# A change to a kernel

A Trainium2 kernel in raw Bass. Each change is traced through the code before it is run; then its result is given, and at the end why.

## The inputs

From the reference program:

~~~python
kernel_name = 'mk_cond_resid_d1_seqx_r2_cf21ce'
_drawn_inputs = setup_inputs
def setup_inputs(seed: int=0):
    np.random.seed(seed)
    _w = jnp.asarray
    def _rec_inputs():
        import jax
        import jax.numpy as jnp
        _rk = jax.random.key(seed)
        x = -0.0003929 + 0.9999 * jax.random.normal(jax.random.fold_in(_rk, 1), (32, 512, 512), jnp.float32)
        _lenS = 512 - jax.random.randint(jax.random.fold_in(_rk, 7), (32,), 0, max(1, 512 // 4) + 1, jnp.int32)
        _lenS2 = 512 - jax.random.randint(jax.random.fold_in(_rk, 8), (32,), 0, max(1, 512 // 4) + 1, jnp.int32)
        fside_Bx1x1024x16_0 = 0.00222621 + 0.99962 * jax.random.normal(jax.random.fold_in(_rk, 11), (32, 1, 512, 16), jnp.float32)
        cond_1024 = -0.00745576 + 0.997402 * jax.random.normal(jax.random.fold_in(_rk, 12), (32, 512), jnp.float32)
        return (x, fside_Bx1x1024x16_0, cond_1024)
    x, fside_Bx1x1024x16_0, cond_1024 = _rec_inputs()
    def _L0_cond_setup():
        import jax, jax.numpy as jnp
        import numpy as np
        B, F_, IN, OUT, R = (32, 256, 512, 512, 16)
        key = jax.random.key(seed)
        ks = jax.random.split(key, 6)
        x = jax.random.normal(ks[0], (B, F_, IN), dtype=jnp.float32)
        u = jax.random.normal(ks[1], (B, 1, OUT, R), dtype=jnp.float32)
        v = jax.random.normal(ks[2], (B, 1, IN, R), dtype=jnp.float32)
        b = jax.random.normal(ks[3], (B, 1, OUT), dtype=jnp.float32)
        lim = 1.0 / np.sqrt(IN)
        W = jax.random.uniform(ks[4], (OUT, IN), minval=-lim, maxval=lim, dtype=jnp.float32)
        fc_bias = jax.random.uniform(ks[5], (OUT,), minval=-lim, maxval=lim, dtype=jnp.float32)
        return {'x': x, 'u': u, 'v': v, 'b': b, 'W': W, 'fc_bias': fc_bias}
    _L0_cond_all = _L0_cond_setup()
    _L0_cond_in = {k: v for k, v in _L0_cond_all.items() if k in ('W', 'fc_bias')}
    del _L0_cond_all
    return {'x': x, 'fside_Bx1x1024x16_0': fside_Bx1x1024x16_0, 'cond_1024': cond_1024, 'L0_cond_W': _L0_cond_in['W'], 'L0_cond_fc_bias': _L0_cond_in['fc_bias']}
def setup_inputs(seed=0):
    import zlib
    import numpy as np
    out = dict(_drawn_inputs(seed))
    spreads = {}
    factors = {'fside_Bx1x1024x16_0': 8.0, 'L0_cond_fc_bias': 3.98}
    for name, (base, spread) in spreads.items():
        noise = np.random.default_rng([zlib.crc32(name.encode()), seed]).standard_normal(out[name].shape)
        drawn = base * np.exp(spread * noise) if base else spread * noise
        out[name] = jnp.asarray(drawn.astype(out[name].dtype))
    for name, factor in factors.items():
        out[name] = (out[name] * factor).astype(out[name].dtype)
    return out
~~~

## The kernel

This version passes the check below.

~~~python
from contextlib import ExitStack
import concourse.bass as bass
from concourse import mybir
P = 128
UNROLL = 4
def cond_residual_kernel(nc, x_t, w_t, factors, cond, fc_bias, out_t):
    fp32 = mybir.dt.float32
    fp32r = mybir.dt.float32r
    ALU = mybir.AluOpType
    ACT = mybir.ActivationFunctionType
    BATCHES, FEATURES, ROWS = x_t.shape
    CHUNKS = FEATURES // P
    GROUPS = BATCHES // UNROLL
    RANK = factors.shape[0] // UNROLL
    UPDATE_SCALE = 1.0 / (FEATURES * RANK)
    X_SLOTS = UNROLL
    SLOTS = 2
    STACK = 4
    TILES = P // (STACK * RANK)
    STACK_DMAS = 5 * TILES
    HALF = CHUNKS // 2
    PIECEWISE = 2
    WARM_UPS = 5
    ctx = ExitStack()
    with ctx:
        def sb(name, shape, dt):
            return ctx.enter_context(nc.sbuf_tensor(name, shape, dt))
        def ps(name, shape, dt):
            return ctx.enter_context(nc.psum_tensor(name, shape, dt))
        def sem(name):
            return ctx.enter_context(nc.semaphore(name))
        base_w = sb("base_w", [P, CHUNKS, FEATURES], fp32)
        full_w = sb("full_w", [P, CHUNKS, FEATURES], fp32)
        w_high = [sb(f"w_high{s}", [P, CHUNKS, FEATURES], fp32r) for s in range(SLOTS)]
        w_low = [sb(f"w_low{s}", [P, CHUNKS, FEATURES], fp32r) for s in range(SLOTS)]
        x_in = [sb(f"x_in{s}", [P, CHUNKS, ROWS], fp32) for s in range(X_SLOTS)]
        x_high = [sb(f"x_high{s}", [P, CHUNKS, ROWS], fp32r) for s in range(SLOTS)]
        x_low = [sb(f"x_low{s}", [P, CHUNKS, ROWS], fp32r) for s in range(SLOTS)]
        result = [sb(f"result{s}", [P, CHUNKS, ROWS], fp32) for s in range(SLOTS)]
        f_first = sb("f_first", [P, FEATURES], fp32)
        f_parts = sb("f_parts", [UNROLL * RANK, GROUPS, 3, FEATURES], fp32)
        f_stack = [sb(f"f_stack{s}", [P, 2, FEATURES], fp32r) for s in range(SLOTS)]
        cond_sb = sb("cond_sb", [P, BATCHES, CHUNKS], fp32)
        fc_sb = sb("fc_sb", [P, CHUNKS], fp32)
        bias = sb("bias", [P, BATCHES * CHUNKS], fp32)
        idle = sb("idle", [P, ROWS], mybir.dt.bfloat16)
        idle_gelu = sb("idle_gelu", [P, 1], fp32)
        update = ps("update", [P, CHUNKS, FEATURES], fp32)
        y = [ps(f"y{m}", [P, ROWS], fp32) for m in range(CHUNKS)]
        f_first_loaded = sem("f_first_loaded")
        f_loaded = [sem("f_loaded_group0"), sem("f_loaded_rest")]
        bias_loaded = sem("bias_loaded")
        w_loaded = [sem(f"w_loaded{c}") for c in range(CHUNKS)]
        x_first_loaded = [sem(f"x_first_loaded{c}") for c in range(CHUNKS)]
        x_loaded = [sem(f"x_loaded{s}") for s in range(X_SLOTS)]
        f_high_ready = sem("f_high_ready")
        f_low_ready = sem("f_low_ready")
        stacked = [sem(f"stacked{s}") for s in range(SLOTS)]
        bias_ready = sem("bias_ready")
        idle_zeroed = sem("idle_zeroed")
        f_first_zeroed = sem("f_first_zeroed")
        update_ready = sem("update_ready")
        full_w_ready = sem("full_w_ready")
        w_high_ready = sem("w_high_ready")
        w_low_ready = sem("w_low_ready")
        x_high_ready = sem("x_high_ready")
        x_low_ready = sem("x_low_ready")
        y_ready = sem("y_ready")
        gelu_ready = sem("gelu_ready")
        result_ready = sem("result_ready")
        stored = [sem(f"stored{s}") for s in range(SLOTS)]
        def made(b):
            if isinstance(b, int) and b < PIECEWISE:
                return CHUNKS * (b + 1)
            return CHUNKS * PIECEWISE + b - (PIECEWISE - 1)
        def piecewise(t, j):
            return isinstance(t, int) and UNROLL * t + j < PIECEWISE
        def batch_chunks(dram, b, chunks):
            return dram[bass.ds(b, 1)].rearrange("a (p c) f -> p (a c) f", c=CHUNKS)[:, chunks, :]
        def groups(engine, step):
            for j in range(UNROLL):
                step(0, j)
            with engine.Fori(1, GROUPS - 1) as t:
                for j in range(UNROLL):
                    step(t, j)
            for j in range(UNROLL):
                step(GROUPS - 1, j)
        def is_first(t, j):
            return isinstance(t, int) and t == 0 and j == 0
        def is_last(t, j):
            return isinstance(t, int) and t == GROUPS - 1 and j == UNROLL - 1
        def next_batch(t, j):
            return t + (j + 1) // UNROLL, (j + 1) % UNROLL
        block = ctx.enter_context(nc.Block())
        @block.sync
        def _(sp):
            def load_x(t, j):
                sp.dma_start(x_in[j][:, :, :],
                             batch_chunks(x_t, UNROLL * t + j, slice(0, CHUNKS))).then_inc(x_loaded[j], 16)
            def stack_factors(t, j):
                parts = f_parts[j * RANK:(j + 1) * RANK, bass.ds(t, 1), :, :].rearrange("r a h i -> r (a h) i")
                slot = j % SLOTS
                high, low = parts[:, 0:1, :], parts[:, 1:2, :]
                for copy in range(TILES):
                    row = copy * STACK * RANK
                    for g, sides, pair in ((0, slice(0, 2), high.to_broadcast([RANK, 2, FEATURES])),
                                           (1, slice(0, 2), parts[:, 0:2, :]),
                                           (2, slice(0, 1), low), (2, slice(1, 2), high),
                                           (3, slice(0, 2), low.to_broadcast([RANK, 2, FEATURES]))):
                        sp.dma_start(f_stack[slot][row + g * RANK:row + (g + 1) * RANK, sides, :].bitcast(fp32),
                                     pair).then_inc(stacked[slot], 16)
            for c in range(CHUNKS):
                sp.dma_start(base_w[:, c, :], w_t[:, c, :]).then_inc(w_loaded[c], 16)
                if c == 0:
                    sp.wait_ge(f_first_zeroed, 1)
                    sp.dma_start(f_first[0:RANK, :], factors[0:RANK, 0, :]).then_inc(f_first_loaded, 16)
                if c == 1:
                    sp.dma_start(f_parts[:, 0, 2, :], factors[:, 0, :]).then_inc(f_loaded[0], 16)
                sp.dma_start(x_in[0][:, c, :],
                             x_t[0].rearrange("(p c) f -> p c f", c=CHUNKS)[:, c, :]).then_inc(x_first_loaded[c], 16)
            load_x(0, 1)
            sp.dma_start(cond_sb[:, :, :], cond).then_inc(bias_loaded, 16)
            sp.dma_start(fc_sb[:, :], fc_bias).then_inc(bias_loaded, 16)
            sp.wait_ge(f_low_ready, 1)
            stack_factors(0, 1)
            stack_factors(0, 2)
            sp.dma_start(f_parts[:, 1:GROUPS, 2, :], factors[:, 1:GROUPS, :]).then_inc(f_loaded[1], 16)
            for j in range(2, X_SLOTS):
                load_x(0, j)
            def step(t, j):
                b = UNROLL * t + j
                last_group = isinstance(t, int) and t == GROUPS - 1
                if not (last_group and j >= UNROLL - 3):
                    t3, j3 = t + (j + 3) // UNROLL, (j + 3) % UNROLL
                    sp.wait_ge(update_ready, made(b + 1))
                    stack_factors(t3, j3)
                parts = [slice(0, HALF), slice(HALF, CHUNKS)]
                if is_last(t, j):
                    parts[1:] = [slice(m, m + 1) for m in range(HALF, CHUNKS)]
                for n, part in enumerate(parts):
                    sp.wait_ge(result_ready, 2 * b + n + 1)
                    sp.dma_start(batch_chunks(out_t, b, part),
                                 result[j % SLOTS][:, part, :]).then_inc(stored[j % SLOTS], 16)
                if j == 0 and not last_group:
                    sp.wait_ge(f_low_ready, t + 2)
                if not last_group:
                    load_x(t + 1, j)
            groups(sp, step)
            sp.wait_ge(stored[0], 2 * 16 * BATCHES // SLOTS)
            sp.wait_ge(stored[1], 2 * 16 * BATCHES // SLOTS + 16 * (HALF - 1))
        @block.scalar
        def _(act):
            def split_factors(t):
                act.wait_ge(f_loaded[0 if isinstance(t, int) and t == 0 else 1], 16)
                nc.scalar.activation(f_parts[:, bass.ds(t, 1), 0, :].bitcast(fp32r),
                                     f_parts[:, bass.ds(t, 1), 2, :], ACT.Copy).then_inc(f_high_ready, 1)
            def split_x(t, j):
                act.wait_ge(x_loaded[j], 16 * (t + 1) if j else 16 * t)
                b = UNROLL * t + j
                if not (isinstance(t, int) and b < SLOTS):
                    act.wait_ge(y_ready, CHUNKS * (b - 1))
                nc.scalar.activation(x_high[j % SLOTS][:, :, :], x_in[j][:, :, :],
                                     ACT.Copy).then_inc(x_high_ready, 1)
            def split_w(t, j):
                act.wait_ge(full_w_ready, made(UNROLL * t + j))
                nc.scalar.activation(w_high[j % SLOTS][:, :, :], full_w[:, :, :],
                                     ACT.Copy).then_inc(w_high_ready, 1)
            def high_pieces(b, c):
                if b == 0:
                    act.wait_ge(x_first_loaded[c], 16)
                else:
                    act.wait_ge(x_loaded[b], 16)
                nc.scalar.activation(x_high[b][:, c, :], x_in[b][:, c, :], ACT.Copy).then_inc(x_high_ready, 1)
                act.wait_ge(full_w_ready, CHUNKS * b + c + 1)
                nc.scalar.activation(w_high[b][:, c, :], full_w[:, c, :], ACT.Copy).then_inc(w_high_ready, 1)
            act.wait_ge(idle_zeroed, 1)
            nc.scalar.activation(idle_gelu[:, :], idle[:, 0:1], ACT.Gelu)
            for c in range(CHUNKS):
                high_pieces(0, c)
                if c == 0:
                    split_factors(0)
            def step(t, j):
                b = UNROLL * t + j
                last_group = isinstance(t, int) and t == GROUPS - 1
                tn, jn = next_batch(t, j)
                if piecewise(tn, jn):
                    for c in range(CHUNKS // 2):
                        high_pieces(b + 1, c)
                elif not is_last(t, j):
                    split_x(tn, jn)
                    if piecewise(t, j):
                        split_w(tn, jn)
                for m in range(CHUNKS):
                    act.wait_ge(y_ready, CHUNKS * b + m + 1)
                    if m == 0 and not (isinstance(t, int) and b < SLOTS):
                        act.wait_ge(stored[j % SLOTS], 2 * 16 * (UNROLL // SLOTS * t + j // SLOTS))
                    if m == 0 and is_first(t, j):
                        act.wait_ge(bias_ready, 1)
                    nc.scalar.activation(result[j % SLOTS][:, m, :], y[m][:, :], ACT.Gelu,
                                         bias=bias[:, bass.ds(b * CHUNKS + m, 1)]).then_inc(gelu_ready, 1)
                    if m == 0 and not is_last(t, j) and not piecewise(t, j):
                        split_w(tn, jn)
                if piecewise(tn, jn):
                    for c in range(CHUNKS // 2, CHUNKS):
                        high_pieces(b + 1, c)
                if j == 0 and not last_group:
                    split_factors(t + 1)
            groups(act, step)
        @block.vector
        def _(dve):
            def low_part(out, whole, high, ready):
                nc.vector.tensor_tensor(out, whole, high.bitcast(fp32), ALU.subtract).then_inc(ready, 1)
            def full_weights(chunks):
                nc.vector.scalar_tensor_tensor(full_w[:, chunks, :], update[:, chunks, :], UPDATE_SCALE,
                                               base_w[:, chunks, :], ALU.mult, ALU.add).then_inc(full_w_ready, 1)
            def low_factors(t):
                dve.wait_ge(f_high_ready, t + 1)
                low_part(f_parts[:, bass.ds(t, 1), 1, :].bitcast(fp32r), f_parts[:, bass.ds(t, 1), 2, :],
                         f_parts[:, bass.ds(t, 1), 0, :], f_low_ready)
            def pieces(b, c):
                n, one = CHUNKS * b + c + 1, slice(c, c + 1)
                dve.wait_ge(update_ready, n)
                if b == 0:
                    dve.wait_ge(w_loaded[c], 16)
                else:
                    dve.wait_ge(w_high_ready, n - CHUNKS)
                    dve.wait_ge(w_low_ready, n - CHUNKS)
                full_weights(one)
                dve.wait_ge(x_high_ready, n)
                low_part(x_low[b][:, one, :], x_in[b][:, one, :], x_high[b][:, one, :], x_low_ready)
                dve.wait_ge(w_high_ready, n)
                low_part(w_low[b][:, one, :], full_w[:, one, :], w_high[b][:, one, :], w_low_ready)
            nc.vector.memset(f_first[:, :], 0.0).then_inc(f_first_zeroed, 1)
            for c in range(CHUNKS):
                pieces(0, c)
                if c == 0:
                    low_factors(0)
            dve.wait_ge(bias_loaded, 2 * 16)
            nc.vector.tensor_tensor(bias[:, :].rearrange("p (b m) -> p b m", m=CHUNKS), cond_sb[:, :, :],
                                    fc_sb[:, :].rearrange("p (a m) -> p a m", a=1)
                                    .to_broadcast([P, BATCHES, CHUNKS]), ALU.add).then_inc(bias_ready, 1)
            def add_x(t, j, chunks):
                dve.wait_ge(gelu_ready, CHUNKS * (UNROLL * t + j) + chunks.stop)
                part = result[j % SLOTS][:, chunks, :]
                nc.vector.tensor_tensor(part, part, x_in[j][:, chunks, :], ALU.add).then_inc(result_ready, 1)
            def finish_previous(t, j):
                if not is_first(t, j):
                    tp, jp = (t, j - 1) if j else (t - 1, UNROLL - 1)
                    add_x(tp, jp, slice(HALF, CHUNKS))
                if j == 1 and not (isinstance(t, int) and t == GROUPS - 1):
                    low_factors(t + 1)
            def step(t, j):
                b = UNROLL * t + j
                tn, jn = next_batch(t, j)
                slot = jn % SLOTS
                if piecewise(tn, jn):
                    for c in range(CHUNKS):
                        pieces(b + 1, c)
                elif not is_last(t, j):
                    dve.wait_ge(update_ready, made(b + 1))
                    dve.wait_ge(w_high_ready, made(b))
                    dve.wait_ge(w_low_ready, made(b))
                    full_weights(slice(0, CHUNKS))
                if not piecewise(t, j):
                    finish_previous(t, j)
                if not is_last(t, j) and not piecewise(tn, jn):
                    dve.wait_ge(x_high_ready, made(b + 1))
                    low_part(x_low[slot][:, :, :], x_in[jn][:, :, :], x_high[slot][:, :, :], x_low_ready)
                    dve.wait_ge(w_high_ready, made(b + 1))
                    low_part(w_low[slot][:, :, :], full_w[:, :, :], w_high[slot][:, :, :], w_low_ready)
                if piecewise(t, j):
                    finish_previous(t, j)
                add_x(t, j, slice(0, HALF))
            groups(dve, step)
            for m in range(HALF, CHUNKS):
                add_x(GROUPS - 1, UNROLL - 1, slice(m, m + 1))
        @block.gpsimd
        def _(pool):
            nc.gpsimd.memset(idle[:, :], 0.0).then_inc(idle_zeroed, 1)
        @block.tensor
        def _(pe):
            def high_high(slot, m, c):
                nc.tensor.matmul(y[m][:, :], w_high[slot][:, c, m * P:(m + 1) * P], x_high[slot][:, c, :],
                                 start=(c == 0), stop=False)
            def high_low(slot, m, c):
                nc.tensor.matmul(y[m][:, :], w_high[slot][:, c, m * P:(m + 1) * P], x_low[slot][:, c, :],
                                 start=False, stop=False)
            def low_high(slot, m, c):
                mm = nc.tensor.matmul(y[m][:, :], w_low[slot][:, c, m * P:(m + 1) * P], x_high[slot][:, c, :],
                                      start=False, stop=(c == CHUNKS - 1))
                if c == CHUNKS - 1:
                    mm.then_inc(y_ready, 1)
            def piece(b, c):
                n = CHUNKS * b + c + 1
                if c == CHUNKS - 1:
                    pe.wait_ge(x_low_ready, n)
                    pe.wait_ge(w_low_ready, n)
                    for m in range(CHUNKS):
                        high_high(b, m, c)
                        high_low(b, m, c)
                        low_high(b, m, c)
                    return
                pe.wait_ge(x_high_ready, n)
                pe.wait_ge(w_high_ready, n)
                for m in range(CHUNKS):
                    if b > 0 and c == 0:
                        pe.wait_ge(gelu_ready, CHUNKS * (b - 1) + m + 1)
                    high_high(b, m, c)
                pe.wait_ge(x_low_ready, n)
                for m in range(CHUNKS):
                    high_low(b, m, c)
                pe.wait_ge(w_low_ready, n)
                for m in range(CHUNKS):
                    low_high(b, m, c)
            def first_update(c):
                nc.tensor.matmul(update[:, c, :], f_first[:, c * P:(c + 1) * P], f_first[:, :],
                                 start=True, stop=True).then_inc(update_ready, 1)
            def rank_update(t, j):
                slot = j % SLOTS
                b = UNROLL * t + j
                uses = UNROLL // SLOTS * t + (j // SLOTS + 1 if slot else j // SLOTS)
                pe.wait_ge(stacked[slot], 16 * STACK_DMAS * uses)
                pe.wait_ge(full_w_ready, made(b - 1))
                for c in range(CHUNKS):
                    tile = slice(c % TILES * STACK * RANK, (c % TILES + 1) * STACK * RANK)
                    mm = nc.tensor.matmul(update[:, c, :], f_stack[slot][tile, 0, c * P:(c + 1) * P],
                                          f_stack[slot][tile, 1, :], start=True, stop=True)
                    if piecewise(t, j) or c == CHUNKS - 1:
                        mm.then_inc(update_ready, 1)
            pe.wait_ge(idle_zeroed, 1)
            for _ in range(WARM_UPS):
                nc.tensor.matmul(y[0][:, :], idle[:, 0:P], idle[:, :], start=True, stop=True)
            pe.wait_ge(f_first_loaded, 16)
            for c in range(CHUNKS - 1):
                first_update(c)
            for c in range(CHUNKS):
                if c == 1:
                    first_update(CHUNKS - 1)
                if c == CHUNKS // 2:
                    rank_update(0, 1)
                piece(0, c)
            def step(t, j):
                b = UNROLL * t + j
                slot = j % SLOTS
                if is_first(t, j):
                    return
                if piecewise(t, j):
                    for c in range(CHUNKS):
                        if c == CHUNKS // 2:
                            rank_update(*next_batch(t, j))
                        piece(b, c)
                    return
                if not is_last(t, j):
                    rank_update(*next_batch(t, j))
                pe.wait_ge(w_high_ready, made(b))
                pe.wait_ge(x_low_ready, made(b))
                for m in range(CHUNKS):
                    pe.wait_ge(gelu_ready, CHUNKS * (b - 1) + m + 1)
                    for c in range(CHUNKS):
                        high_high(slot, m, c)
                        high_low(slot, m, c)
                    if m == 0:
                        pe.wait_ge(w_low_ready, made(b))
                    for c in range(CHUNKS):
                        low_high(slot, m, c)
            groups(pe, step)
def kernel(x, fside_Bx1x1024x16_0, cond_1024, L0_cond_W, L0_cond_fc_bias):
    import numpy as np
    import concourse.bacc as bacc
    from concourse import mybir as _mybir
    from concourse.bass_utils import run_bass_kernel_spmd
    x = np.asarray(x)
    batches, rows, features = x.shape
    chunks = features // P
    rank = fside_Bx1x1024x16_0.shape[-1]
    x_t = np.ascontiguousarray(x.transpose(0, 2, 1))
    w_t = np.ascontiguousarray(np.asarray(L0_cond_W).reshape(P, chunks, P, chunks).transpose(2, 3, 1, 0)
                               .reshape(P, chunks, features))
    factors = np.asarray(fside_Bx1x1024x16_0).reshape(batches // UNROLL, UNROLL, P, chunks, rank)
    factors = np.ascontiguousarray(factors.transpose(1, 4, 0, 3, 2).reshape(UNROLL * rank, batches // UNROLL, features))
    cond = np.ascontiguousarray(np.asarray(cond_1024).reshape(batches, P, chunks).transpose(1, 0, 2))
    fc_bias = np.ascontiguousarray(np.asarray(L0_cond_fc_bias).reshape(P, chunks))
    nc = bacc.Bacc("TRN2", target_bir_lowering=False, num_devices=1)
    arrays = {"x_t": x_t, "w_t": w_t, "factors": factors, "cond": cond, "fc_bias": fc_bias}
    args = [nc.dram_tensor(name, a.shape, _mybir.dt.from_np(a.dtype), kind="ExternalInput").ap()
            for name, a in arrays.items()]
    out_t = nc.dram_tensor("out_t", x_t.shape, _mybir.dt.float32, kind="ExternalOutput").ap()
    cond_residual_kernel(nc, *args, out_t)
    got = run_bass_kernel_spmd(nc, [arrays], core_ids=[0])
    return np.ascontiguousarray(got.results[0]["out_t"].transpose(0, 2, 1))
~~~

## The check

Each version is built for the chip and then run in the instruction-level simulator with its race detector on. The run must end, and the outputs must be finite and agree with the reference within bounds. A version can fail by a data race, a semaphore race, a deadlock, NaN or inf, wrong values, a read of memory that it has not written, or a refusal by the build. The simulator fills memory that was never written with NaN and refuses most reads of bytes that still belong to an earlier tile.

## Change 1, to the kernel above

~~~diff
--- before.py
+++ after.py
@@ -15,12 +15,13 @@
     UPDATE_SCALE = 1.0 / (FEATURES * RANK)
     X_SLOTS = UNROLL
     SLOTS = 2
-    STACK = 4
-    TILES = P // (STACK * RANK)
+    TILES = 2
+    TILE = P // TILES
     STACK_DMAS = 5 * TILES
     HALF = CHUNKS // 2
     PIECEWISE = 2
     WARM_UPS = 5
+    PHASES = ((0, 1), (2, 3), (1, 0), (3, 2))
     ctx = ExitStack()
     with ctx:
         def sb(name, shape, dt):
@@ -37,7 +38,7 @@
         x_high = [sb(f"x_high{s}", [P, CHUNKS, ROWS], fp32r) for s in range(SLOTS)]
         x_low = [sb(f"x_low{s}", [P, CHUNKS, ROWS], fp32r) for s in range(SLOTS)]
         result = [sb(f"result{s}", [P, CHUNKS, ROWS], fp32) for s in range(SLOTS)]
-        f_first = sb("f_first", [P, FEATURES], fp32)
+        f_first = sb("f_first", [RANK, FEATURES], fp32)
         f_parts = sb("f_parts", [UNROLL * RANK, GROUPS, 3, FEATURES], fp32)
         f_stack = [sb(f"f_stack{s}", [P, 2, FEATURES], fp32r) for s in range(SLOTS)]
         cond_sb = sb("cond_sb", [P, BATCHES, CHUNKS], fp32)
@@ -58,7 +59,6 @@
         stacked = [sem(f"stacked{s}") for s in range(SLOTS)]
         bias_ready = sem("bias_ready")
         idle_zeroed = sem("idle_zeroed")
-        f_first_zeroed = sem("f_first_zeroed")
         update_ready = sem("update_ready")
         full_w_ready = sem("full_w_ready")
         w_high_ready = sem("w_high_ready")
@@ -89,6 +89,10 @@
             return isinstance(t, int) and t == 0 and j == 0
         def is_last(t, j):
             return isinstance(t, int) and t == GROUPS - 1 and j == UNROLL - 1
+        def is_whole(t, j):
+            return piecewise(t, j) or is_last(t, j)
+        def half_rows(half):
+            return slice(half * TILE, (half + 1) * TILE)
         def next_batch(t, j):
             return t + (j + 1) // UNROLL, (j + 1) % UNROLL
         block = ctx.enter_context(nc.Block())
@@ -102,22 +106,16 @@
                 slot = j % SLOTS
                 high, low = parts[:, 0:1, :], parts[:, 1:2, :]
                 for copy in range(TILES):
-                    row = copy * STACK * RANK
+                    row = copy * TILE
                     for g, sides, pair in ((0, slice(0, 2), high.to_broadcast([RANK, 2, FEATURES])),
                                            (1, slice(0, 2), parts[:, 0:2, :]),
                                            (2, slice(0, 1), low), (2, slice(1, 2), high),
                                            (3, slice(0, 2), low.to_broadcast([RANK, 2, FEATURES]))):
                         sp.dma_start(f_stack[slot][row + g * RANK:row + (g + 1) * RANK, sides, :].bitcast(fp32),
                                      pair).then_inc(stacked[slot], 16)
+            sp.dma_start(f_first[:, :], factors[0:RANK, 0, :]).then_inc(f_first_loaded, 16)
             for c in range(CHUNKS):
                 sp.dma_start(base_w[:, c, :], w_t[:, c, :]).then_inc(w_loaded[c], 16)
-                if c == 0:
-                    sp.wait_ge(f_first_zeroed, 1)
-                    sp.dma_start(f_first[0:RANK, :], factors[0:RANK, 0, :]).then_inc(f_first_loaded, 16)
-                if c == 1:
-                    sp.dma_start(f_parts[:, 0, 2, :], factors[:, 0, :]).then_inc(f_loaded[0], 16)
-                sp.dma_start(x_in[0][:, c, :],
-                             x_t[0].rearrange("(p c) f -> p c f", c=CHUNKS)[:, c, :]).then_inc(x_first_loaded[c], 16)
             load_x(0, 1)
             sp.dma_start(cond_sb[:, :, :], cond).then_inc(bias_loaded, 16)
             sp.dma_start(fc_sb[:, :], fc_bias).then_inc(bias_loaded, 16)
@@ -173,6 +171,11 @@
                 nc.scalar.activation(x_high[b][:, c, :], x_in[b][:, c, :], ACT.Copy).then_inc(x_high_ready, 1)
                 act.wait_ge(full_w_ready, CHUNKS * b + c + 1)
                 nc.scalar.activation(w_high[b][:, c, :], full_w[:, c, :], ACT.Copy).then_inc(w_high_ready, 1)
+            for c in range(CHUNKS):
+                act.dma_start(x_in[0][:, c, :],
+                              x_t[0].rearrange("(p c) f -> p c f", c=CHUNKS)[:, c, :]).then_inc(x_first_loaded[c], 16)
+                if c == 0:
+                    act.dma_start(f_parts[:, 0, 2, :], factors[:, 0, :]).then_inc(f_loaded[0], 16)
             act.wait_ge(idle_zeroed, 1)
             nc.scalar.activation(idle_gelu[:, :], idle[:, 0:1], ACT.Gelu)
             for c in range(CHUNKS):
@@ -191,7 +194,7 @@
                     if piecewise(t, j):
                         split_w(tn, jn)
                 for m in range(CHUNKS):
-                    act.wait_ge(y_ready, CHUNKS * b + m + 1)
+                    act.wait_ge(y_ready, CHUNKS * b + (m if is_whole(t, j) else m // TILES * TILES + 1) + 1)
                     if m == 0 and not (isinstance(t, int) and b < SLOTS):
                         act.wait_ge(stored[j % SLOTS], 2 * 16 * (UNROLL // SLOTS * t + j // SLOTS))
                     if m == 0 and is_first(t, j):
@@ -230,7 +233,6 @@
                 low_part(x_low[b][:, one, :], x_in[b][:, one, :], x_high[b][:, one, :], x_low_ready)
                 dve.wait_ge(w_high_ready, n)
                 low_part(w_low[b][:, one, :], full_w[:, one, :], w_high[b][:, one, :], w_low_ready)
-            nc.vector.memset(f_first[:, :], 0.0).then_inc(f_first_zeroed, 1)
             for c in range(CHUNKS):
                 pieces(0, c)
                 if c == 0:
@@ -290,6 +292,28 @@
                                       start=False, stop=(c == CHUNKS - 1))
                 if c == CHUNKS - 1:
                     mm.then_inc(y_ready, 1)
+            def half_product(w, x, half, m, c, first, last):
+                rows = half_rows(half)
+                return nc.tensor.matmul(y[m][:, :], w[rows, c, m * P:(m + 1) * P], x[rows, c, :],
+                                        start=first, stop=last)
+            def halves(b, slot, phase):
+                tiles = PHASES[phase]
+                opens = phase < CHUNKS // TILES
+                if opens:
+                    pe.wait_ge(gelu_ready, CHUNKS * (b - 1) + max(tiles) + 1)
+                for c in range(CHUNKS):
+                    for half, m in enumerate(tiles):
+                        half_product(w_high[slot], x_high[slot], half, m, c, opens and c == 0, False)
+                    for half, m in enumerate(tiles):
+                        half_product(w_high[slot], x_low[slot], half, m, c, False, False)
+                if phase == 0:
+                    pe.wait_ge(w_low_ready, made(b))
+                for c in range(CHUNKS):
+                    for half, m in enumerate(tiles):
+                        mm = half_product(w_low[slot], x_high[slot], half, m, c, False,
+                                          not opens and c == CHUNKS - 1)
+                        if not opens and c == CHUNKS - 1:
+                            mm.then_inc(y_ready, 1)
             def piece(b, c):
                 n = CHUNKS * b + c + 1
                 if c == CHUNKS - 1:
@@ -322,9 +346,9 @@
                 pe.wait_ge(stacked[slot], 16 * STACK_DMAS * uses)
                 pe.wait_ge(full_w_ready, made(b - 1))
                 for c in range(CHUNKS):
-                    tile = slice(c % TILES * STACK * RANK, (c % TILES + 1) * STACK * RANK)
-                    mm = nc.tensor.matmul(update[:, c, :], f_stack[slot][tile, 0, c * P:(c + 1) * P],
-                                          f_stack[slot][tile, 1, :], start=True, stop=True)
+                    rows = half_rows(c % TILES)
+                    mm = nc.tensor.matmul(update[:, c, :], f_stack[slot][rows, 0, c * P:(c + 1) * P],
+                                          f_stack[slot][rows, 1, :], start=True, stop=True)
                     if piecewise(t, j) or c == CHUNKS - 1:
                         mm.then_inc(update_ready, 1)
             pe.wait_ge(idle_zeroed, 1)
@@ -354,6 +378,10 @@
                     rank_update(*next_batch(t, j))
                 pe.wait_ge(w_high_ready, made(b))
                 pe.wait_ge(x_low_ready, made(b))
+                if not is_last(t, j):
+                    for phase in range(CHUNKS):
+                        halves(b, slot, phase)
+                    return
                 for m in range(CHUNKS):
                     pe.wait_ge(gelu_ready, CHUNKS * (b - 1) + m + 1)
                     for c in range(CHUNKS):
~~~

### Trace

1. Hunks in order.
- Constants: `STACK` goes; `TILES = 2`, `TILE = 64`; `PHASES` added. The old `TILES` was 128 // (4·16) = 2, so `STACK_DMAS` stays 10.
- `f_first` shrinks from [128, 512] to [16, 512].
- Semaphore `f_first_zeroed` removed.
- Helpers `is_whole`, `half_rows`.
- SP: `row = copy * TILE`; `f_first` load moved to the front with no wait; the `f_parts` group-0 load and the `x_in[0]` chunk loads leave SP.
- ACT: issues those loads, same semaphores `x_first_loaded[c]`, `f_loaded[0]`.
- ACT: new `y_ready` threshold.
- DVE: memset of `f_first` removed.
- PE: `half_product`, `halves`; 64-row matmuls into PSUM `y[0..3]`, waits on `gelu_ready`, `w_low_ready`, increments `y_ready`.
- PE: `rank_update` uses `half_rows(c % TILES)`.
- PE `step`: batches 2..30 run four `halves` phases.

2. Stacking and `rank_update`. Old `row` = copy·64, new `copy * TILE` = 0, 64. Old tile slice was (c%2)·64..+64, and `half_rows` gives the same. Nothing changes.

3. `f_first`. The only writer is `sp.dma_start(f_first[:, :], factors[0:RANK, 0, :])`, shape [16, 512], which fills the whole tensor. The reader `first_update` uses `f_first[:, c*P:(c+1)*P]` [16,128] and `f_first[:, :]` [16,512], both starting at partition 0, output [128,512], one bank. PE waits `pe.wait_ge(f_first_loaded, 16)`. The zero rows added nothing to the product before, so K=16 gives the same sums. The removed wait on `f_first_zeroed` guarded only the memset, which is gone with it.

4. Loads moved to ACT. Each DMA has a semaphore of its own. Readers of `x_in[0][:, c]`: ACT waits `x_first_loaded[c], 16`; DVE reads after `x_high_ready >= n`, which follows that wait. `split_factors(0)` waits `f_loaded[0], 16`. SP's `stack_factors(0,1)` waits `f_low_ready >= 1`, downstream of that. The SP write `f_parts[:, 1:GROUPS, 2, :]` is disjoint from group 0. SP's reload `load_x(1, 0)` comes after `result_ready >= 2`, which follows `gelu_ready` and so all four first loads. The DMAs on ACT have no waits before them, so no cycle forms.

5. Phases by hand, b = 2, slot 0.
- Phase 0, tiles (0,1), opens: rows 0-63 to y0, rows 64-127 to y1.
- Phase 1, (2,3), opens: rows 0-63 to y2, rows 64-127 to y3.
- Phase 2, (1,0): rows 0-63 to y1, rows 64-127 to y0.
- Phase 3, (3,2): rows 0-63 to y3, rows 64-127 to y2.

Each y[m] gets both K halves, for all c, with high·high, high·low and low·high. `start` is set once per bank, at `opens and c == 0` on the high·high product, the first write to that bank. Each `y[m]` is [128,512] fp32 = 2 KiB, a bank of its own, so no start clears another group's bits. The sums are complete.

6. `y_ready` counts. Phase 2 increments for y1 (4b+1), then y0 (4b+2); phase 3 for y3 (4b+3), then y2 (4b+4). That is four per batch, as before. The ACT expression is `CHUNKS*b + (m // TILES * TILES + 1) + 1`: m=0,1 wait 4b+2; m=2,3 wait 4b+4. For b=2 that is 10, 10, 12, 12, and y0 and y1 are both done at 10. For b=30 it is 122, 122, 124, 124. For b=0, 1 and 31, `is_whole` keeps 4b+m+1, which matches the in-order increments; b=31 ends at 128. `split_x` waits `CHUNKS * (b - 1)`, the end of batch b-2, unchanged.

7. Overwrite of y against the previous Gelu. Phase 0 waits `gelu_ready >= 4(b-1)+2`; phase 1 waits `4(b-1)+4`. ACT increments in m order, so these cover y0,y1 and y2,y3. For b=2: 6 and 8. ACT reads y0,y1 while PE phase 3 writes y2,y3, which are other banks. The next batch's phase 0 writes y0,y1 while ACT may read y2,y3, again other banks. For b=31 the old loop waits 120+m+1. This closes.

8. Operand waits. `w_high_ready` and `x_low_ready` at `made(b)` precede the phases; `x_low` follows `x_high_ready` on DVE. `w_low_ready` is waited in phase 0 before the first `w_low` read. Overwriting slot buffers: `split_w(b+1)` runs after the Gelu of (b, m=0), later than the end of batch b-1 on PE. These hold.

9. Deadlock? PE batch b: `rank_update(b+1)` needs `full_w_ready made(b)`, from DVE step b-1, which needs `update_ready made(b)` and the w halves of b-1. `w_high made(b)` comes from `split_w` after the Gelu of (b-1, 0), now at `y_ready` 4(b-1)+2, reached in phase 2 of b-1. Phase 3 of b-1 waits on nothing, so PE finishes it regardless. No cycle forms.

10. Do two row tiles write one bank with nothing between them? The Trainium skill, PSUM — Partial Sum Buffer, quotes that different row tiles cannot access one bank at the same time and that software must synchronise them. It reports the collision error or silently wrong sums for two such TensorE writes. The Trainium skill, TensorE: Matmul & The Clock Gate, states that matmuls start and end in program order but that those on different row groups run concurrently. In-order completion therefore does not keep them apart.
- Within a phase the two tiles write different banks.
- Phase 0 to 1 and phase 1 to 2: the last writes are y0,y1 then y2,y3, followed by y2,y3 then y1,y0. Adjacent matmuls use different banks.
- Phase 2 to 3: y1,y0 then y3,y2, different banks.

11. Same bank, other tile, across phases. y1 is written by rows 64-127 in phase 0 and by rows 0-63 in phase 2. y0, y2 and y3 are swapped in the same way. Between phase 0 and phase 2 lie the 24 matmuls of phase 1 and `pe.wait_ge(gelu_ready, 4(b-1)+4)`, which concerns batch b-1's Gelus, not phase 0's completion. Opening phases carry no `then_inc`, since increments need `not opens`. So no semaphore orders the write of y1 by tile 1 against the write of y1 by tile 0. On the chip, phase 1's matmuls on each tile sit between them and in-order start and end make real overlap implausible. Still, the skill asks for software synchronisation, and only queue order separates the pair. In the earlier code `update[:, c]` always came from tile c%2 after `full_w_ready made(b-1)`, which is downstream of `update_ready`, so there every cross-tile pair had a semaphore chain.

12. Legality. Operands are fp32r at partitions 0 or 64, with `w` and `x` sharing `rows`; output partition 0, M=128, N=512. The row tile position matches the start partition, a legal 0/64. SBUF use shrinks or stays equal.

13. Weighing. Counts, values, initialisation and legality close in steps 2-9 and 12. The open point is step 11: from b=2, phase 2, `half_product(..., half=0, m=1)` accumulates into y1, last written by the other row tile with no completion wait between. If the detector treats cross-row-tile writes to one bank as unordered without a semaphore, this is met on every schedule; if it honours the intervening phase, the version passes. The forecast is a PSUM bank conflict.

Verdict before the run: it fails with a data race (chance of passing: 42 in 100).

### Result

The version failed with a data race.

~~~text
PsumBankConflict: PSUM bank conflict (core 0): PE WRITE(y1) and the earlier PE WRITE(y1) both use PSUM bank 5, partitions 0-31, and nothing orders them: the earlier instruction is PE instruction #141 and engine PE is only synchronized with PE instructions through #113. PSUM collision: two Tensor Engine matmuls from different row tiles (stationary operands at SBUF partitions 64 and 0, tiling mode 64x128) write the same PSUM bank quadrant (partitions 0-127 and 0-127) without ordering. The PE array runs different row tiles of one tiling mode concurrently; on trn2 this is NRT error 1004 (PSUM_COLLISION) at 4 or more fp32 columns per matmul and silently wrong sums at 1-2 columns.
Prior Instruction I-1231 :  PE Matmult out=[dt.float32@y1_set:[[512, 128], [1, 512]]] in=[dt.float32r@x_high0_set+132608:[[2048, 64], [1, 512]], dt.float32r@w_low0_set+132736:[[2048, 64], [1, 128]]] start_tensor_calc=False stop_tensor_calc=False tile_size=(64, 128) tile_position=(64, 0) 
Current Instruction I-1257 :  PE Matmult out=[dt.float32@y1_set:[[512, 128], [1, 512]]] in=[dt.float32r@x_high0_set:[[2048, 64], [1, 512]], dt.float32r@w_high0_set+128:[[2048, 64], [1, 128]]] start_tensor_calc=False stop_tensor_calc=False tile_size=(64, 128) tile_position=(0, 0) 
~~~

## Trying a fix

Step 11 found this: #141 (I-1231) is phase 0's last `w_low0` product into y1 at partition 64; I-1257 opens phase 2 there at partition 0. PE's known progress stops at #113. A repair must make each opening phase's completion awaited before its banks change tiles.

~~~diff
--- before.py
+++ after.py
@@ -67,4 +67,5 @@
         x_low_ready = sem("x_low_ready")
         y_ready = sem("y_ready")
+        half_ready = sem("half_ready")
         gelu_ready = sem("gelu_ready")
         result_ready = sem("result_ready")
@@ -302,4 +303,6 @@
                 if opens:
                     pe.wait_ge(gelu_ready, CHUNKS * (b - 1) + max(tiles) + 1)
+                else:
+                    pe.wait_ge(half_ready, CHUNKS * (b - PIECEWISE) + TILES * (phase - 1))
                 for c in range(CHUNKS):
                     for half, m in enumerate(tiles):
@@ -313,6 +316,6 @@
                         mm = half_product(w_low[slot], x_high[slot], half, m, c, False,
                                           not opens and c == CHUNKS - 1)
-                        if not opens and c == CHUNKS - 1:
-                            mm.then_inc(y_ready, 1)
+                        if c == CHUNKS - 1:
+                            mm.then_inc(half_ready if opens else y_ready, 1)
             def piece(b, c):
                 n = CHUNKS * b + c + 1
~~~

Opening phases now add four to `half_ready` per batch. Batch 2 waits for 2 before phase 2 and 4 before phase 3; batch 30 for 114 and 116, so both bank pairs are covered. Phase 1's uncounted increments follow phase 0's on PE, as with `y_ready`. Every counted increment precedes its wait, so no deadlock arises. Between batches the Gelu waits separate the tiles. The remaining risk is a hidden fault behind batch 2. Chance of passing: 90 in 100.

The patched version passed the check.

The run confirms that waiting on `half_ready` removes the reported conflict and that no fault the check can see lay behind it; the patched version was not run on a chip. This cures the fault with a real completion order. `PHASES` and the row tiling stay whole. PE gives up running phases 2 and 3 freely behind phases 0 and 1.

## Why change 1 failed

The rule is the one step 10 takes from the Trainium skill, PSUM — Partial Sum Buffer: software must synchronise different row tiles that write one bank. Before the change every `y[m]` matmul used all 128 rows, so its bank had no second row tile within a batch.

Chip harm is unsettled: the error named is for concurrent writes, and phase 1's 24 matmuls separate this pair.

The trace in hindsight. Step 11 decided it: opening phases raise no semaphore, so the cross-tile writes of y1 have only queue order. Step 13 named the reported pair.

False, without effect on the outcome:
- Step 8, "`split_w(b+1)` runs after the Gelu of (b, m=0)", and step 9's matching claim. For b=1, `split_w` of batch 2 runs before the Gelus, behind `split_x`'s `y_ready >= 4`.
- Step 11, "always came from tile c%2". Batch 0's `update` came from `first_update` on `f_first`.

Step 13 left open how the detector would judge the intervening phase. The result settles it: such a phase does not count as ordering, and in the patched version two semaphore waits do. Step 11's "real overlap implausible" on the chip stays not run.

To carry over. When different row tiles of one tiling mode write the same PSUM bank and quadrant, as here after K was split, find, for each switch of tile there, an explicit PE drain between the two tiles' matmuls, or a PE wait before the new tile's first matmul that depends, directly or through another engine's semaphore, on an increment attached to the earlier tile's last matmul or a later one. Matmuls issued in between do not satisfy the race detector.
